# A change to a kernel

A Trainium2 kernel in Tile for eight cores. Each change is traced through the code before it is run; then its result is given, and at the end why.

## The inputs

From the reference program:

~~~python
kernel_name = 'mk_prb_d1_jaxref_r8_7fb352'
~~~

The reference program's inputs, by name, type and shape, before any split over the cores:

~~~text
L0_attn_x: bfloat16 [4, 1024, 128]
L0_attn_ln1_w: bfloat16 [128]
L0_attn_ln1_b: bfloat16 [128]
L0_attn_wqkv_w: bfloat16 [128, 384]
L0_attn_wg_w: bfloat16 [128, 128]
L0_attn_wo_w: bfloat16 [128, 128]
L0_attn_gn_w: bfloat16 [2]
L0_attn_gn_b: bfloat16 [2]
L0_attn_ln2_w: bfloat16 [128]
L0_attn_ln2_b: bfloat16 [128]
L0_attn_w1_w: bfloat16 [128, 128]
L0_attn_w1_b: bfloat16 [128]
L0_attn_w2_w: bfloat16 [128, 128]
L0_attn_w2_b: bfloat16 [128]
L0_ffn_Wfc_s: bfloat16 [128, 512]
L0_ffn_bfc_s: bfloat16 [512]
L0_ffn_Wproj_s: bfloat16 [512, 128]
L0_ffn_bproj_s: bfloat16 [128]
L0_ffn_Wr: bfloat16 [128, 8]
L0_ffn_Wfc: bfloat16 [8, 128, 512]
L0_ffn_bfc: bfloat16 [8, 512]
L0_ffn_Wproj: bfloat16 [8, 512, 128]
L0_ffn_bproj: bfloat16 [8, 128]
~~~

## The kernel

This version passes the check below.

~~~python
import numpy as np
import concourse.bass as bass
import concourse.tile as tile
from concourse import mybir
from concourse.libnrt import (
    PhysicalAddress,
    get_dma_mask_from_physical,
    logical_to_physical_core_id,
)
BF = mybir.dt.bfloat16
F32 = mybir.dt.float32
ALU = mybir.AluOpType
ACTF = mybir.ActivationFunctionType
P = 128
S = 1024
HALF = 512
NJ = 4
HD = 64
ROT = 32
EPS = 1e-5
NE = 8
def input_shard_spec():
    return {"L0_attn_x": (("core_a", "core_b"), "hbm", None)}
def _bf16(a):
    import ml_dtypes
    return np.ascontiguousarray(np.asarray(a, np.float32).astype(ml_dtypes.bfloat16))
def _tables():
    half = np.arange(0, ROT, 2, dtype=np.float64)
    inv = 1.0 / 10000.0 ** (half / ROT)
    t = np.arange(S, dtype=np.float64)
    fr = np.repeat(t[:, None] * inv, 2, axis=-1)
    sv = (half + 0.4 * ROT) / (1.4 * ROT)
    sc = sv[None, :] ** (((t - S // 2) / 512.0)[:, None])
    sc = np.concatenate([sc, sc], -1)
    cos, sin = np.cos(fr), np.sin(fr)
    sgn = np.where(np.arange(ROT) % 2 == 0, -1.0, 1.0)
    tab = np.zeros((2, P, 4, HALF), np.float64)
    for h in range(2):
        g = 1.0 - 2.0 ** (-5.0 - h)
        for w, (scale, dec) in enumerate(
            ((sc, g ** (t - HALF)), (1.0 / sc, g ** (HALF - t)))
        ):
            C = np.ones((S, HD))
            Sn = np.zeros((S, HD))
            C[:, :ROT] = cos * scale
            Sn[:, :ROT] = sin * scale * sgn
            C *= dec[:, None]
            Sn *= dec[:, None]
            for c in range(2):
                r = slice(c * HALF, (c + 1) * HALF)
                tab[c, h * HD : (h + 1) * HD, 2 * w] = C[r].T
                tab[c, h * HD : (h + 1) * HD, 2 * w + 1] = Sn[r].T
    bd = np.zeros((2, P, P))
    bd[1, :HD, :HD] = 1.0
    bd[1, HD:, HD:] = 1.0
    return np.concatenate([tab.reshape(2, P, 4 * HALF), bd], axis=2)
def _consts():
    ident = np.eye(P)
    tri = np.triu(np.ones((P, P)))
    return np.concatenate([ident, tri, np.ones((P, P))], 1)
def kernel(tc: tile.TileContext, ins: dict, outs: list) -> None:
    nc = tc.nc
    x = ins["L0_attn_x"]
    out = outs[0]
    A = lambda n: ins["L0_attn_" + n]
    M = lambda n: ins["L0_ffn_" + n]
    tab_d = nc.inline_tensor(_bf16(_tables()), name="rot_tab")
    con_d = nc.inline_tensor(_bf16(_consts()), name="con_tab")
    blk = np.zeros((P, P), np.float32)
    blk[:HD, :HD] = 1.0 / 256.0
    blk[HD:, HD:] = 1.0 / 256.0
    blk_d = nc.inline_tensor(blk, name="blk_tab")
    import contextlib
    with contextlib.ExitStack() as st:
        cp = st.enter_context(tc.tile_pool(name="cp", bufs=1))
        hp = st.enter_context(tc.tile_pool(name="hp", bufs=3))
        psf = st.enter_context(tc.psum_pool(name="psf", bufs=2))
        psp = st.enter_context(tc.psum_pool(name="psp", bufs=2))
        psa = st.enter_context(tc.psum_pool(name="psa", bufs=1))
        pst = st.enter_context(tc.psum_pool(name="pst", bufs=3))
        def T(shape, dt, name):
            return cp.tile(list(shape), dt, name=name)
        def at(shape, dt=F32):
            return pst.tile(list(shape), dt, name="at", tag="at")
        warm = T([P, HALF], BF, "warm")
        nc.vector.memset(warm[:], 0.0)
        xt = T([P, NJ, P], BF, "xt")
        nc.sync.dma_start(out=xt[:], in_=x[0].rearrange("(p j) d -> p j d", j=NJ))
        con = T([P, 3 * P], BF, "con")
        nc.scalar.dma_start(out=con[:], in_=con_d[:, :])
        ident = con[:, 0:P]
        tri = con[:, P : 2 * P]
        ones = con[:, 2 * P : 3 * P]
        def pcol(eng, ap, name):
            t = T([P, 1], BF, name)
            eng.dma_start(out=t[:], in_=ap.rearrange("(p o) -> p o", o=1))
            return t
        pid = nc.sync.partition_id()
        par = pid % 2
        wqkv = T([P, 3, 2, HD], BF, "wqkv")
        wq_v = A("wqkv_w").rearrange("p (h t d) -> p t h d", h=2, t=3)
        for h in range(2):
            nc.sync.dma_start(out=wqkv[:, :, h, :], in_=wq_v[:, :, h, :])
        wfs = T([P, 512], BF, "wfs")
        nc.scalar.dma_start(out=wfs[:], in_=M("Wfc_s")[:, :])
        bf_all = T([P, 9, 4], BF, "bf_all")
        nc.scalar.dma_start(out=bf_all[:, 8, :], in_=M("bfc_s").rearrange("(p c) -> p c", c=4))
        ln1w = pcol(nc.sync, A("ln1_w"), "ln1w")
        ln1b = pcol(nc.sync, A("ln1_b"), "ln1b")
        wr = T([P, NE], BF, "wr")
        nc.scalar.dma_start(out=wr[:], in_=M("Wr")[:, :])
        wps = T([P, 4, P], BF, "wps")
        nc.scalar.dma_start(out=wps[:], in_=M("Wproj_s").rearrange("(p c) d -> p c d", c=4))
        nc.scalar.dma_start(out=bf_all[:, 0:8, :], in_=M("bfc").rearrange("e (p c) -> p e c", c=4))
        tab = T([P, 4 * HALF + P], BF, "tab")
        nc.sync.dma_start(
            out=tab[:], in_=tab_d[bass.ds(par, 1), :, :].rearrange("a p f -> p (a f)")
        )
        wg = T([P, P], BF, "wg")
        nc.sync.dma_start(out=wg[:], in_=A("wg_w")[:, :])
        wf = T([P, NE, 512], BF, "wf")
        wp = T([P, NE, 4, P], BF, "wp")
        def load_experts(e0):
            nc.sync.dma_start(
                out=wf[:, e0 : e0 + 2, :], in_=M("Wfc")[e0 : e0 + 2].rearrange("e p f -> p e f")
            )
            nc.sync.dma_start(
                out=wp[:, e0 : e0 + 2, :, :].rearrange("p e c d -> p e (c d)"),
                in_=M("Wproj")[e0 : e0 + 2].rearrange("e (p c) d -> p e (c d)", c=4),
            )
        load_experts(0)
        gnw = T([P, 1], BF, "gnw")
        gnb = T([P, 1], BF, "gnb")
        for t, ap in ((gnw, A("gn_w")), (gnb, A("gn_b"))):
            for h in range(2):
                nc.sync.dma_start(
                    out=t[h * HD : (h + 1) * HD, :],
                    in_=ap[h : h + 1].partition_broadcast(HD),
                )
        wo = T([P, P], BF, "wo")
        nc.sync.dma_start(out=wo[:], in_=A("wo_w")[:, :])
        load_experts(2)
        blk_t = T([P, P], F32, "blk_t")
        nc.sync.dma_start(out=blk_t[:], in_=blk_d[:, :])
        load_experts(4)
        load_experts(6)
        w1 = T([P, P], BF, "w1")
        nc.sync.dma_start(out=w1[:], in_=A("w1_w")[:, :])
        ln2w = pcol(nc.sync, A("ln2_w"), "ln2w")
        ln2b = pcol(nc.sync, A("ln2_b"), "ln2b")
        w1b = pcol(nc.sync, A("w1_b"), "w1b")
        w2 = T([P, P], BF, "w2")
        nc.sync.dma_start(out=w2[:], in_=A("w2_w")[:, :])
        bo = T([10, P], BF, "bo")
        nc.sync.dma_start(out=bo[0:8, :], in_=M("bproj")[:, :])
        nc.sync.dma_start(out=bo[8:9, :], in_=M("bproj_s").rearrange("(o d) -> o d", o=1))
        nc.sync.dma_start(out=bo[9:10, :], in_=A("w2_b").rearrange("(o d) -> o d", o=1))
        s_snd = T([P, P], F32, "s_snd")
        s_rcv = T([P, P], F32, "s_rcv")
        g_snd = T([P, 2], F32, "g_snd")
        g_rcv = T([P, 2], F32, "g_rcv")
        fin = T([P, NJ, P], BF, "fin")
        gat = T([P, 8, NJ, P], BF, "gat")
        mhalf = T([P, NJ], F32, "mhalf")
        nc.gpsimd.memset(mhalf[:], -0.5)
        vz = T([P, NJ, 3, HD], BF, "vz")
        nc.vector.memset(vz[:, :, 1, :], 0.0)
        gT = T([10, HALF], BF, "gT")
        nc.vector.memset(gT[:], 1.0)
        cc = st.enter_context(
            tc.collective(
                replica_groups=[list(range(8))],
                shared_outs=[s_rcv[:], g_rcv[:], gat[:]],
                sems=4,
            )
        )
        def peer(arm, rank):
            base = arm.logical - arm.logical % 8
            src = int(arm) % 128
            dst = logical_to_physical_core_id(base + rank, arm.node_id_4, trn_type="TRN2")
            pa = PhysicalAddress.from_phys(dst, node_id=arm.node_id_4)
            return pa.pnc, pa.rid, get_dma_mask_from_physical(src, dst)
        def exchange(dst, src, sem):
            for arm in tc.SwitchCoreId([mybir.EngineType.Pool], n=128):
                pnc, rid, mask = peer(arm, (arm.logical % 8) ^ 1)
                cc.remote_dma(
                    dst, src, remote_sem=sem, pid=pnc, routing_id=rid, dma_engine_mask=mask
                )
                cc.wait_inc(sem, bin(mask).count("1"), acquire=[dst], expected_ns=1500)
        def ln_stats(src, name):
            st6 = T([P, NJ, 6], F32, name + "st")
            mv = T([P, NJ, 2], F32, name + "mv")
            for j in range(NJ):
                nc.vector.bn_stats(st6[:, j, :], src[:, j, :])
            for j in range(NJ):
                nc.vector.bn_aggr(mv[:, j, :], st6[:, j, :])
            return mv
        ET = mybir.EngineType
        st.enter_context(
            tc.manual_schedule(engines={ET.PE, ET.Activation, ET.DVE, ET.Pool})
        )
        V, G, ACT, PE = nc.vector, nc.gpsimd, nc.scalar, nc.tensor
        bc = lambda ap: ap.unsqueeze(2).broadcast_to([P, NJ, NE])
        jsl = lambda j: slice(j * P, (j + 1) * P)
        wps_t = at([P, HALF])
        for _ in range(7):
            PE.matmul(wps_t[:], lhsT=warm[:, 0:P], rhs=warm[:], start=True, stop=True)
        wact = T([P, 8], BF, "wact")
        ACT.activation(wact[:], warm[:, 0:8], ACTF.Gelu_apprx_tanh)
        mv = ln_stats(xt, "l1")
        mean, var = mv[:, :, 0], mv[:, :, 1]
        pw = T([P, 2, NJ], F32, "pw")
        rs = T([P, 2, NJ], F32, "rs")
        V.tensor_scalar(pw[:, 0, :], var, EPS, None, ALU.add)
        G.tensor_tensor(rs[:, 0, :], pw[:, 0, :], mhalf[:], ALU.pow)
        V.scalar_tensor_tensor(pw[:, 1, :], pw[:, 0, :], EPS, var, ALU.mult, ALU.add)
        G.tensor_tensor(rs[:, 1, :], pw[:, 1, :], mhalf[:], ALU.pow)
        ws = T([P, 2, 2, HD], BF, "ws")
        G.tensor_copy(ws[:, :, :, 0::2], wqkv[:, 0:2, :, 1::2])
        G.tensor_copy(ws[:, :, :, 1::2], wqkv[:, 0:2, :, 0::2])
        xTp = at([P, HALF], BF)
        for j in range(NJ):
            PE.transpose(xTp[:, jsl(j)], xt[:, j, :], ident)
        xT = T([P, HALF], BF, "xT")
        ACT.copy(xT[:], xTp[:])
        for _ in range(4):
            PE.matmul(wps_t[:], lhsT=warm[:, 0:P], rhs=warm[:], start=True, stop=True)
        xn = T([P, NJ, P], BF, "xn")
        h0 = T([P, NJ, P], BF, "h0")
        xnTp = at([P, HALF], BF)
        for j in range(NJ):
            V.tensor_scalar(
                xn[:, j, :], xt[:, j, :], mv[:, j, 0:1], rs[:, 0, j : j + 1], ALU.subtract, ALU.mult
            )
            PE.transpose(xnTp[:, jsl(j)], xn[:, j, :], ident)
        xnT = T([P, HALF], BF, "xnT")
        ACT.copy(xnT[:], xnTp[:])
        lp = at([P, 5, NE])
        for j in range(NJ):
            PE.matmul(lp[:, j, :], lhsT=xT[:, jsl(j)], rhs=wr[:], start=True, stop=True)
        PE.matmul(lp[:, 4, :], lhsT=ones, rhs=wr[:], start=True, stop=True)
        acc = psa.tile([P, NJ, P], F32, name="acc")
        units = [(e, c) for e in [8] + list(range(NE)) for c in range(4)]
        state = dict(k=0, macc=None, last=None)
        hid, prs = {}, {}
        gate = T([P, NJ, NE], F32, "gate")
        def finish_expert(e):
            tm = hp.tile([P, NJ, P], F32 if e == 0 else BF, name="tm", tag="tm" if e else "tm0")
            V.tensor_tensor(
                tm[:], prs[e][:], gate[:, :, e : e + 1].broadcast_to([P, NJ, P]), ALU.mult
            )
            if e == 0:
                state["macc"] = tm
            else:
                G.tensor_tensor(state["macc"][:], state["macc"][:], tm[:], ALU.add)
        def proj(k):
            e, c = units[k]
            if e == 8:
                dst, w, st_, sp_ = acc, wps, c == 0, False
            else:
                if c == 0:
                    prs[e] = psp.tile([P, NJ, P], F32, name="pr", tag="pr")
                dst, w, st_, sp_ = prs[e], wp[:, e], c == 0, c == 3
            for j in range(NJ):
                PE.matmul(
                    dst[:, j, :], lhsT=hid[k][:, jsl(j)], rhs=w[:, c, :],
                    start=st_ and j == 0, stop=sp_ and j == NJ - 1,
                )
            if e < NE - 1 and c == 3:
                finish_expert(e)
        def step(n=1):
            for _ in range(n):
                k = state["k"]
                if k >= len(units):
                    return
                state["k"] += 1
                e, c = units[k]
                f = psf.tile([P, HALF], F32, name="fc", tag="fc")
                lw = wfs[:, c::4] if e == 8 else wf[:, e, c::4]
                PE.matmul(f[:], lhsT=lw, rhs=xnT[:], start=True, stop=True)
                hid[k] = hp.tile([P, HALF], BF, name="hid", tag="hid")
                ACT.activation(hid[k][:], f[:], ACTF.Gelu_apprx_tanh, bias=bf_all[:, e, c : c + 1])
                if k >= 2:
                    proj(k - 2)
        lraw = T([P, 5, NE], F32, "lraw")
        lt = T([P, NJ, NE], F32, "lt")
        ld = T([P, NJ, NE], F32, "ld")
        L = T([P, NJ, NE], F32, "L")
        mx = T([P, NJ, 8], F32, "mx")
        ms = T([P, NJ], F32, "ms")
        dl = T([P, NJ, NE], F32, "dl")
        tg = T([P, NJ, NE], F32, "tg")
        mk = T([P, NJ, NE], F32, "mk")
        tg2 = T([P, NJ, NE], F32, "tg2")
        gbf = T([P, NJ, NE], BF, "gbf")
        step(1)
        hTp = at([P, HALF], BF)
        for j in range(NJ):
            V.tensor_scalar(
                h0[:, j, :], xt[:, j, :], mv[:, j, 0:1], rs[:, 1, j : j + 1], ALU.subtract, ALU.mult
            )
            PE.transpose(hTp[:, jsl(j)], h0[:, j, :], ident)
        V.tensor_copy(lraw[:], lp[:])
        V.tensor_tensor(lt[:], lraw[:, 4:5, :].broadcast_to([P, NJ, NE]), bc(mean), ALU.mult)
        hT = T([P, HALF], BF, "hT")
        V.tensor_scalar(
            hT[:].rearrange("d (p j) -> d j p", j=NJ),
            hTp[:].rearrange("d (j p) -> d j p", j=NJ),
            ln1w[:], ln1b[:], ALU.mult, ALU.add,
        )
        step(1)
        def qk_mm(t):
            a, b = at([P, HALF]), at([P, HALF])
            PE.matmul(a[:], lhsT=wqkv[:, t].rearrange("p h d -> p (h d)"), rhs=hT[:], start=True, stop=True)
            PE.matmul(b[:], lhsT=ws[:, t].rearrange("p h d -> p (h d)"), rhs=hT[:], start=True, stop=True)
            return a, b
        def rot(t, a, b):
            t1 = T([P, HALF], BF, f"t1_{t}")
            t2 = T([P, HALF], BF, f"t2_{t}")
            r = T([P, HALF], BF, f"rt_{t}")
            V.tensor_tensor(t1[:], a[:], tab[:, (2 * t) * HALF : (2 * t + 1) * HALF], ALU.mult)
            V.tensor_tensor(t2[:], b[:], tab[:, (2 * t + 1) * HALF : (2 * t + 2) * HALF], ALU.mult)
            V.tensor_tensor(r[:], t1[:], t2[:], ALU.add)
            return r
        ka, kb = qk_mm(1)
        V.tensor_tensor(ld[:], lraw[:, 0:NJ, :], lt[:], ALU.subtract)
        V.tensor_tensor(L[:], ld[:], bc(rs[:, 0, :]), ALU.mult)
        kT = rot(1, ka, kb)
        vp = at([P, NJ, 2, HD])
        for j in range(NJ):
            PE.matmul(
                vp[:, j].rearrange("p h d -> p (h d)"), lhsT=hT[:, jsl(j)],
                rhs=wqkv[:, 2].rearrange("p h d -> p (h d)"), start=True, stop=True,
            )
        ACT.copy(vz[:, :, 0::2, :], vp[:])
        step(1)
        qa, qb = qk_mm(0)
        step(1)
        ktp = at([P, NJ, P], BF)
        for j in range(NJ):
            PE.transpose(ktp[:, j, :], kT[:, jsl(j)], ident)
        kt = T([P, NJ, P], BF, "kt")
        ACT.copy(kt[:], ktp[:])
        qT = rot(0, qa, qb)
        for j in range(NJ):
            V.max(mx[:, j, :], L[:, j, :])
        V.tensor_tensor(ms[:], mx[:, :, 0], mx[:, :, 1], ALU.add)
        V.scalar_tensor_tensor(dl[:], L[:], 2.0, bc(ms[:]), ALU.mult, ALU.subtract)
        step(1)
        sp = at([P, NJ, P])
        for i in (3, 0, 1, 2):
            for j in range(i + 1):
                PE.matmul(
                    sp[:, i, :], lhsT=kt[:, j, :], rhs=vz[:, j, 0::2, :],
                    start=(j == 0), stop=(j == i),
                )
        V.tensor_copy(s_snd[:], sp[:, 3, :])
        exchange(s_rcv[:], s_snd[:], cc.sems[0])
        sm = T([P, 3, P], BF, "sm")
        V.memset(sm[:], 0.0)
        for h in range(2):
            hs = slice(h * HD, (h + 1) * HD)
            V.tensor_copy(sm[hs, :, hs], sp[hs, 0:3, hs])
        ACT.activation(tg[:], dl[:], ACTF.Tanh, scale=0.5)
        step(1)
        scs = [at([P, NJ, P]) for _ in range(2)]
        for i in range(NJ):
            for h in range(2):
                hs = slice(h * HD, (h + 1) * HD)
                PE.matmul(scs[h][:, i, :], lhsT=kT[hs, jsl(i)], rhs=qT[hs, jsl(i)], start=True, stop=True)
        Pm = T([P, 2, NJ, P], BF, "Pm")
        for h in range(2):
            V.tensor_tensor(Pm[:, h], scs[h][:], tri.unsqueeze(1).broadcast_to([P, NJ, P]), ALU.mult)
        V.tensor_tensor(mk[:], L[:], bc(mx[:, :, 1]), ALU.is_ge)
        V.tensor_scalar(tg2[:], tg[:], 0.5, 0.5, ALU.mult, ALU.add)
        step(1)
        gp = at([P, HALF])
        PE.matmul(gp[:], lhsT=wg[:], rhs=hT[:], start=True, stop=True)
        th = T([P, HALF], F32, "th")
        ACT.activation(th[:], gp[:], ACTF.Tanh, scale=0.5)
        gs = T([P, HALF], F32, "gs")
        ACT.copy(gs[:], gp[:])
        u = T([P, HALF], F32, "u")
        ACT.activation(u[:], th[:], ACTF.Square, scale=-1.0, bias=1.0)
        u4 = T([P, HALF], F32, "u4")
        G.tensor_scalar(u4[:], u[:], 4.0, None, ALU.add)
        s0 = T([P, P], BF, "s0")
        V.tensor_tensor(s0[:], s_rcv[:], tab[:, 4 * HALF : 4 * HALF + P], ALU.mult)
        V.tensor_tensor(gate[:], tg2[:], mk[:], ALU.mult)
        V.tensor_copy(gbf[:], gate[:])
        step(1)
        rp = at([P, HALF])
        vf = vz[:].rearrange("p j t d -> p j (t d)")
        for j in range(NJ):
            for h in range(2):
                PE.matmul(
                    rp[:, jsl(j)], lhsT=vf[:, j, h * HD : h * HD + P], rhs=Pm[:, h, j, :],
                    start=(h == 0 and j == 0), stop=False,
                )
            if j > 0:
                PE.matmul(rp[:, jsl(j)], lhsT=sm[:, j - 1, :], rhs=qT[:, jsl(j)], start=False, stop=False)
        step(1)
        PE.matmul(rp[:], lhsT=s0[:], rhs=qT[:], start=False, stop=True)
        gst = T([P, 6], F32, "gst")
        V.bn_stats(gst[:], rp[:])
        V.tensor_tensor(g_snd[:, 0:1], gst[:, 1:2], gst[:, 4:5], ALU.add)
        gq1 = T([P, 2], F32, "gq1")
        V.tensor_tensor(gq1[:], gst[:, 1:5:3], gst[:, 1:5:3], ALU.mult)
        gq2 = T([P, 2], F32, "gq2")
        V.scalar_tensor_tensor(gq2[:], gst[:, 2:6:3], 1.0 / 256.0, gq1[:], ALU.mult, ALU.add)
        V.tensor_tensor(g_snd[:, 1:2], gq2[:, 0:1], gq2[:, 1:2], ALU.add)
        step(1)
        gps = at([P, 2])
        PE.matmul(gps[:], lhsT=blk_t[:], rhs=g_snd[:], start=True, stop=False)
        step(1)
        exchange(g_rcv[:], g_snd[:], cc.sems[1])
        wob = T([P, P], BF, "wob")
        V.tensor_scalar(wob[:], wo[:], gnb[:], None, ALU.mult)
        wow = T([P, P], F32, "wow")
        V.tensor_scalar(wow[:], wo[:], gnw[:], None, ALU.mult)
        ru = T([P, HALF], F32, "ru")
        mt = T([P, HALF], F32, "mt")
        mish = T([P, HALF], BF, "mish")
        def mish_part(j):
            V.reciprocal(ru[:, jsl(j)], u4[:, jsl(j)])
            G.tensor_scalar(mt[:, jsl(j)], ru[:, jsl(j)], 8.0, -1.0, ALU.mult, ALU.add)
            G.tensor_tensor(mish[:, jsl(j)], mt[:, jsl(j)], gs[:, jsl(j)], ALU.mult)
        mish_part(0)
        step(2)
        PE.matmul(gps[:], lhsT=blk_t[:], rhs=g_rcv[:], start=False, stop=True)
        gg = T([P, 2], F32, "gg")
        V.tensor_copy(gg[:], gps[:])
        gm2 = T([P, 1], F32, "gm2")
        V.tensor_tensor(gm2[:], gg[:, 0:1], gg[:, 0:1], ALU.mult)
        gv = T([P, 1], F32, "gv")
        V.scalar_tensor_tensor(gv[:], gg[:, 1:2], EPS, gm2[:], ALU.add, ALU.subtract)
        grs = T([P, 1], F32, "grs")
        G.tensor_tensor(grs[:], gv[:], mhalf[:, 0:1], ALU.pow)
        mish_part(1)
        mish_part(2)
        step(2)
        mish_part(3)
        woa = T([P, P], BF, "woa")
        V.tensor_scalar(woa[:], wow[:], grs[:], None, ALU.mult)
        yT = T([P, HALF], BF, "yT")
        yp = at([P, NJ, P])
        for j in range(NJ):
            PE.matmul(yp[:, j, :], lhsT=ident, rhs=xn[:, j, :], start=(j == 0), stop=False)
        step(2)
        V.scalar_tensor_tensor(yT[:], rp[:], gg[:, 0:1], mish[:], ALU.subtract, ALU.mult)
        for j in range(NJ):
            PE.matmul(yp[:, j, :], lhsT=mish[:, j::NJ], rhs=wob[:], start=False, stop=False)
        step(1)
        for j in range(NJ):
            PE.matmul(yp[:, j, :], lhsT=yT[:, j::NJ], rhs=woa[:], start=False, stop=(j == NJ - 1))
        step(2)
        gTp = at([NE, HALF], BF)
        for j in range(NJ):
            PE.transpose(gTp[:, jsl(j)], gbf[:, j, :], ident)
        mv2 = ln_stats(yp, "l2")
        v2e = T([P, NJ], F32, "v2e")
        V.tensor_scalar(v2e[:], mv2[:, :, 1], EPS, None, ALU.add)
        r2 = T([P, NJ], F32, "r2")
        G.tensor_tensor(r2[:], v2e[:], mhalf[:], ALU.pow)
        y = T([P, NJ, P], F32, "y")
        V.tensor_copy(gT[0:NE, :], gTp[:])
        V.tensor_tensor(y[:], yp[:], xt[:], ALU.add)
        step(2)
        for j in range(NJ):
            PE.matmul(acc[:, j, :], lhsT=gT[:, jsl(j)], rhs=bo[:], start=False, stop=(j == NJ - 1))
        step(2)
        z0 = T([P, NJ, P], BF, "z0")
        zTp = at([P, HALF], BF)
        for j in range(NJ):
            V.tensor_scalar(
                z0[:, j, :], yp[:, j, :], mv2[:, j, 0:1], r2[:, j : j + 1], ALU.subtract, ALU.mult
            )
        G.tensor_tensor(y[:], state["macc"][:], y[:], ALU.add)
        state["macc"] = y
        step(2)
        for j in range(NJ):
            PE.transpose(zTp[:, jsl(j)], z0[:, j, :], ident)
        zT = T([P, HALF], BF, "zT")
        V.tensor_scalar(zT[:], zTp[:], ln2w[:], ln2b[:], ALU.mult, ALU.add)
        step(2)
        fp = at([P, HALF])
        PE.matmul(fp[:], lhsT=w1[:], rhs=zT[:], start=True, stop=True)
        step(36)
        ge = T([P, HALF], BF, "ge")
        ACT.activation(ge[:], fp[:], ACTF.Gelu, bias=w1b[:])
        proj(34)
        proj(35)
        accs = T([P, NJ, P], F32, "accs")
        V.tensor_tensor(accs[:], acc[:], state["macc"][:], ALU.add)
        base = T([P, NJ, P], F32, "base")
        for j in range(NJ):
            V.scalar_tensor_tensor(
                base[:, j, :], prs[7][:, j, :], gate[:, j, NE - 1 : NE], accs[:, j, :], ALU.mult, ALU.add
            )
        wo2 = at([P, NJ, P])
        for i in range(2):
            js = slice(2 * i, 2 * i + 2)
            for j in (2 * i, 2 * i + 1):
                PE.matmul(wo2[:, j, :], lhsT=ge[:, jsl(j)], rhs=w2[:], start=True, stop=True)
            V.tensor_tensor(fin[:, js, :], wo2[:, js, :], base[:, js, :], ALU.add)
        ov = out.rearrange("b s d -> (b s) d").rearrange("(r p j) d -> p r j d", r=8, j=NJ)
        for arm in tc.SwitchCoreId([mybir.EngineType.Pool, mybir.EngineType.SP], n=128):
            me = arm.logical % 8
            if me != 0:
                pnc, rid, mask = peer(arm, 0)
                for i in range(2):
                    js = slice(2 * i, 2 * i + 2)
                    cc.remote_dma(
                        gat[:, me, js, :], fin[:, js, :], remote_sem=cc.sems[2 + i],
                        pid=pnc, routing_id=rid, dma_engine_mask=mask,
                    )
            else:
                n = sum(bin(peer_mask(arm, r)).count("1") for r in range(1, 8))
                nc.sync.dma_start(out=ov[:, 0], in_=fin[:])
                for i in range(2):
                    js = slice(2 * i, 2 * i + 2)
                    cc.wait_inc(cc.sems[2 + i], n, acquire=[gat[:, :, js, :]], expected_ns=1500)
                    nc.sync.dma_start(out=ov[:, 1:8, js, :], in_=gat[:, 1:8, js, :])
def peer_mask(arm, rank):
    base = arm.logical - arm.logical % 8
    src = logical_to_physical_core_id(base + rank, arm.node_id_4, trn_type="TRN2")
    return get_dma_mask_from_physical(src, int(arm) % 128)
~~~

## The check

Each version is built for the chip and then run in the instruction-level simulator with its race detector on. The run must end, and the outputs must be finite and agree with the reference within bounds. A version can fail by a data race, a semaphore race, a deadlock, NaN or inf, wrong values, a read of memory that it has not written, or a refusal by the build. The simulator fills memory that was never written with NaN and refuses most reads of bytes that still belong to an earlier tile. Tile gives a tile its slot at its first write; tiles of one tag take their slots in the order in which the code first writes them, while other ready work may be reordered; a deadlock over slots is found when the kernel is built. The race detector takes semaphore waits and drains, with what follows from them, as order. Queue order serves between TensorE's matmuls and transposes, except in the row-tile case below; on another engine it does not order a compute instruction's write after an earlier compute instruction's read, whatever the distance. It also counts as data races, when nothing orders them, two engines on one PSUM bank and 32-partition quadrant, reads included; two matmuls from different row tiles of one tiling mode into one bank and quadrant; and two Pool instructions in which different Q7 cores both read or both write the same 16 partitions, the cores being counted from each operand's start partition. A wait on an engine's compute instruction covers its earlier compute instructions. Most reads of SBUF or PSUM bytes last written under another tensor's name are refused, padding included.

## Change 1, to the kernel above

~~~diff
--- before.py
+++ after.py
@@ -73,7 +73,7 @@
     import contextlib
     with contextlib.ExitStack() as st:
         cp = st.enter_context(tc.tile_pool(name="cp", bufs=1))
-        hp = st.enter_context(tc.tile_pool(name="hp", bufs=3))
+        hp = st.enter_context(tc.tile_pool(name="hp", bufs=4))
         psf = st.enter_context(tc.psum_pool(name="psf", bufs=2))
         psp = st.enter_context(tc.psum_pool(name="psp", bufs=2))
         psa = st.enter_context(tc.psum_pool(name="psa", bufs=1))
@@ -167,6 +167,8 @@
         nc.vector.memset(vz[:, :, 1, :], 0.0)
         gT = T([10, HALF], BF, "gT")
         nc.vector.memset(gT[:], 1.0)
+        sm = T([P, 3, P], BF, "sm")
+        nc.vector.memset(sm[:], 0.0)
         cc = st.enter_context(
             tc.collective(
                 replica_groups=[list(range(8))],
@@ -241,10 +243,14 @@
         PE.matmul(lp[:, 4, :], lhsT=ones, rhs=wr[:], start=True, stop=True)
         acc = psa.tile([P, NJ, P], F32, name="acc")
         units = [(e, c) for e in [8] + list(range(NE)) for c in range(4)]
-        state = dict(k=0, macc=None, last=None)
+        state = dict(k=0, macc=None, gated=False)
         hid, prs = {}, {}
         gate = T([P, NJ, NE], F32, "gate")
+        pend = []
         def finish_expert(e):
+            if not state["gated"]:
+                pend.append(e)
+                return
             tm = hp.tile([P, NJ, P], F32 if e == 0 else BF, name="tm", tag="tm" if e else "tm0")
             V.tensor_tensor(
                 tm[:], prs[e][:], gate[:, :, e : e + 1].broadcast_to([P, NJ, P]), ALU.mult
@@ -309,6 +315,9 @@
             ln1w[:], ln1b[:], ALU.mult, ALU.add,
         )
         step(1)
+        wps_2 = psp.tile([P, HALF], F32, name="pr", tag="pr")
+        for _ in range(2):
+            PE.matmul(wps_2[:], lhsT=warm[:, 0:P], rhs=warm[:], start=True, stop=True)
         def qk_mm(t):
             a, b = at([P, HALF]), at([P, HALF])
             PE.matmul(a[:], lhsT=wqkv[:, t].rearrange("p h d -> p (h d)"), rhs=hT[:], start=True, stop=True)
@@ -320,11 +329,12 @@
             r = T([P, HALF], BF, f"rt_{t}")
             V.tensor_tensor(t1[:], a[:], tab[:, (2 * t) * HALF : (2 * t + 1) * HALF], ALU.mult)
             V.tensor_tensor(t2[:], b[:], tab[:, (2 * t + 1) * HALF : (2 * t + 2) * HALF], ALU.mult)
+            if t == 1:
+                V.tensor_tensor(ld[:], lraw[:, 0:NJ, :], lt[:], ALU.subtract)
             V.tensor_tensor(r[:], t1[:], t2[:], ALU.add)
             return r
+        step(1)
         ka, kb = qk_mm(1)
-        V.tensor_tensor(ld[:], lraw[:, 0:NJ, :], lt[:], ALU.subtract)
-        V.tensor_tensor(L[:], ld[:], bc(rs[:, 0, :]), ALU.mult)
         kT = rot(1, ka, kb)
         vp = at([P, NJ, 2, HD])
         for j in range(NJ):
@@ -333,19 +343,21 @@
                 rhs=wqkv[:, 2].rearrange("p h d -> p (h d)"), start=True, stop=True,
             )
         ACT.copy(vz[:, :, 0::2, :], vp[:])
+        gp = psp.tile([P, HALF], F32, name="pr", tag="pr")
+        PE.matmul(gp[:], lhsT=wg[:], rhs=hT[:], start=True, stop=True)
         step(1)
         qa, qb = qk_mm(0)
+        qT = rot(0, qa, qb)
+        th = T([P, HALF], F32, "th")
+        ACT.activation(th[:], gp[:], ACTF.Tanh, scale=0.5)
         step(1)
         ktp = at([P, NJ, P], BF)
         for j in range(NJ):
             PE.transpose(ktp[:, j, :], kT[:, jsl(j)], ident)
         kt = T([P, NJ, P], BF, "kt")
         ACT.copy(kt[:], ktp[:])
-        qT = rot(0, qa, qb)
-        for j in range(NJ):
-            V.max(mx[:, j, :], L[:, j, :])
-        V.tensor_tensor(ms[:], mx[:, :, 0], mx[:, :, 1], ALU.add)
-        V.scalar_tensor_tensor(dl[:], L[:], 2.0, bc(ms[:]), ALU.mult, ALU.subtract)
+        gs = T([P, HALF], F32, "gs")
+        ACT.copy(gs[:], gp[:])
         step(1)
         sp = at([P, NJ, P])
         for i in (3, 0, 1, 2):
@@ -354,14 +366,10 @@
                     sp[:, i, :], lhsT=kt[:, j, :], rhs=vz[:, j, 0::2, :],
                     start=(j == 0), stop=(j == i),
                 )
+        u = T([P, HALF], F32, "u")
+        ACT.activation(u[:], th[:], ACTF.Square, scale=-1.0, bias=1.0)
         V.tensor_copy(s_snd[:], sp[:, 3, :])
         exchange(s_rcv[:], s_snd[:], cc.sems[0])
-        sm = T([P, 3, P], BF, "sm")
-        V.memset(sm[:], 0.0)
-        for h in range(2):
-            hs = slice(h * HD, (h + 1) * HD)
-            V.tensor_copy(sm[hs, :, hs], sp[hs, 0:3, hs])
-        ACT.activation(tg[:], dl[:], ACTF.Tanh, scale=0.5)
         step(1)
         scs = [at([P, NJ, P]) for _ in range(2)]
         for i in range(NJ):
@@ -370,25 +378,22 @@
                 PE.matmul(scs[h][:, i, :], lhsT=kT[hs, jsl(i)], rhs=qT[hs, jsl(i)], start=True, stop=True)
         Pm = T([P, 2, NJ, P], BF, "Pm")
         for h in range(2):
+            hs = slice(h * HD, (h + 1) * HD)
+            V.tensor_copy(sm[hs, :, hs], sp[hs, 0:3, hs])
+        V.tensor_tensor(L[:], ld[:], bc(rs[:, 0, :]), ALU.mult)
+        for h in range(2):
             V.tensor_tensor(Pm[:, h], scs[h][:], tri.unsqueeze(1).broadcast_to([P, NJ, P]), ALU.mult)
-        V.tensor_tensor(mk[:], L[:], bc(mx[:, :, 1]), ALU.is_ge)
-        V.tensor_scalar(tg2[:], tg[:], 0.5, 0.5, ALU.mult, ALU.add)
-        step(1)
-        gp = at([P, HALF])
-        PE.matmul(gp[:], lhsT=wg[:], rhs=hT[:], start=True, stop=True)
-        th = T([P, HALF], F32, "th")
-        ACT.activation(th[:], gp[:], ACTF.Tanh, scale=0.5)
-        gs = T([P, HALF], F32, "gs")
-        ACT.copy(gs[:], gp[:])
-        u = T([P, HALF], F32, "u")
-        ACT.activation(u[:], th[:], ACTF.Square, scale=-1.0, bias=1.0)
+        step(2)
+        for j in range(NJ):
+            V.max(mx[:, j, :], L[:, j, :])
         u4 = T([P, HALF], F32, "u4")
-        G.tensor_scalar(u4[:], u[:], 4.0, None, ALU.add)
+        V.tensor_scalar(u4[:], u[:], 4.0, None, ALU.add)
+        V.tensor_tensor(ms[:], mx[:, :, 0], mx[:, :, 1], ALU.add)
         s0 = T([P, P], BF, "s0")
         V.tensor_tensor(s0[:], s_rcv[:], tab[:, 4 * HALF : 4 * HALF + P], ALU.mult)
-        V.tensor_tensor(gate[:], tg2[:], mk[:], ALU.mult)
-        V.tensor_copy(gbf[:], gate[:])
-        step(1)
+        V.scalar_tensor_tensor(dl[:], L[:], 2.0, bc(ms[:]), ALU.mult, ALU.subtract)
+        ACT.activation(tg[:], dl[:], ACTF.Tanh, scale=0.5)
+        V.tensor_tensor(mk[:], L[:], bc(mx[:, :, 1]), ALU.is_ge)
         rp = at([P, HALF])
         vf = vz[:].rearrange("p j t d -> p j (t d)")
         for j in range(NJ):
@@ -399,34 +404,40 @@
                 )
             if j > 0:
                 PE.matmul(rp[:, jsl(j)], lhsT=sm[:, j - 1, :], rhs=qT[:, jsl(j)], start=False, stop=False)
-        step(1)
         PE.matmul(rp[:], lhsT=s0[:], rhs=qT[:], start=False, stop=True)
+        step(1)
         gst = T([P, 6], F32, "gst")
         V.bn_stats(gst[:], rp[:])
+        V.tensor_scalar(tg2[:], tg[:], 0.5, 0.5, ALU.mult, ALU.add)
         V.tensor_tensor(g_snd[:, 0:1], gst[:, 1:2], gst[:, 4:5], ALU.add)
         gq1 = T([P, 2], F32, "gq1")
         V.tensor_tensor(gq1[:], gst[:, 1:5:3], gst[:, 1:5:3], ALU.mult)
+        V.tensor_tensor(gate[:], tg2[:], mk[:], ALU.mult)
         gq2 = T([P, 2], F32, "gq2")
         V.scalar_tensor_tensor(gq2[:], gst[:, 2:6:3], 1.0 / 256.0, gq1[:], ALU.mult, ALU.add)
+        V.tensor_copy(gbf[:], gate[:])
         V.tensor_tensor(g_snd[:, 1:2], gq2[:, 0:1], gq2[:, 1:2], ALU.add)
-        step(1)
-        gps = at([P, 2])
-        PE.matmul(gps[:], lhsT=blk_t[:], rhs=g_snd[:], start=True, stop=False)
-        step(1)
         exchange(g_rcv[:], g_snd[:], cc.sems[1])
+        state["gated"] = True
+        for e in pend:
+            finish_expert(e)
         wob = T([P, P], BF, "wob")
-        V.tensor_scalar(wob[:], wo[:], gnb[:], None, ALU.mult)
         wow = T([P, P], F32, "wow")
-        V.tensor_scalar(wow[:], wo[:], gnw[:], None, ALU.mult)
         ru = T([P, HALF], F32, "ru")
         mt = T([P, HALF], F32, "mt")
         mish = T([P, HALF], BF, "mish")
+        def recip_part(j):
+            V.reciprocal(ru[:, jsl(j)], u4[:, jsl(j)])
         def mish_part(j):
-            V.reciprocal(ru[:, jsl(j)], u4[:, jsl(j)])
             G.tensor_scalar(mt[:, jsl(j)], ru[:, jsl(j)], 8.0, -1.0, ALU.mult, ALU.add)
             G.tensor_tensor(mish[:, jsl(j)], mt[:, jsl(j)], gs[:, jsl(j)], ALU.mult)
-        mish_part(0)
+        step(1)
+        recip_part(0)
+        step(1)
+        recip_part(1)
         step(2)
+        gps = at([P, 2])
+        PE.matmul(gps[:], lhsT=blk_t[:], rhs=g_snd[:], start=True, stop=False)
         PE.matmul(gps[:], lhsT=blk_t[:], rhs=g_rcv[:], start=False, stop=True)
         gg = T([P, 2], F32, "gg")
         V.tensor_copy(gg[:], gps[:])
@@ -436,39 +447,42 @@
         V.scalar_tensor_tensor(gv[:], gg[:, 1:2], EPS, gm2[:], ALU.add, ALU.subtract)
         grs = T([P, 1], F32, "grs")
         G.tensor_tensor(grs[:], gv[:], mhalf[:, 0:1], ALU.pow)
+        mish_part(0)
         mish_part(1)
+        recip_part(2)
+        recip_part(3)
         mish_part(2)
-        step(2)
         mish_part(3)
+        V.tensor_scalar(wob[:], wo[:], gnb[:], None, ALU.mult)
+        V.tensor_scalar(wow[:], wo[:], gnw[:], None, ALU.mult)
         woa = T([P, P], BF, "woa")
         V.tensor_scalar(woa[:], wow[:], grs[:], None, ALU.mult)
         yT = T([P, HALF], BF, "yT")
         yp = at([P, NJ, P])
         for j in range(NJ):
             PE.matmul(yp[:, j, :], lhsT=ident, rhs=xn[:, j, :], start=(j == 0), stop=False)
+        step(3)
+        V.scalar_tensor_tensor(yT[:], rp[:], gg[:, 0:1], mish[:], ALU.subtract, ALU.mult)
         step(2)
-        V.scalar_tensor_tensor(yT[:], rp[:], gg[:, 0:1], mish[:], ALU.subtract, ALU.mult)
         for j in range(NJ):
             PE.matmul(yp[:, j, :], lhsT=mish[:, j::NJ], rhs=wob[:], start=False, stop=False)
-        step(1)
         for j in range(NJ):
             PE.matmul(yp[:, j, :], lhsT=yT[:, j::NJ], rhs=woa[:], start=False, stop=(j == NJ - 1))
-        step(2)
-        gTp = at([NE, HALF], BF)
-        for j in range(NJ):
-            PE.transpose(gTp[:, jsl(j)], gbf[:, j, :], ident)
         mv2 = ln_stats(yp, "l2")
         v2e = T([P, NJ], F32, "v2e")
         V.tensor_scalar(v2e[:], mv2[:, :, 1], EPS, None, ALU.add)
         r2 = T([P, NJ], F32, "r2")
         G.tensor_tensor(r2[:], v2e[:], mhalf[:], ALU.pow)
+        step(2)
+        gTp = at([NE, HALF], BF)
+        for j in range(NJ):
+            PE.transpose(gTp[:, jsl(j)], gbf[:, j, :], ident)
         y = T([P, NJ, P], F32, "y")
         V.tensor_copy(gT[0:NE, :], gTp[:])
         V.tensor_tensor(y[:], yp[:], xt[:], ALU.add)
         step(2)
         for j in range(NJ):
             PE.matmul(acc[:, j, :], lhsT=gT[:, jsl(j)], rhs=bo[:], start=False, stop=(j == NJ - 1))
-        step(2)
         z0 = T([P, NJ, P], BF, "z0")
         zTp = at([P, HALF], BF)
         for j in range(NJ):
@@ -477,7 +491,7 @@
             )
         G.tensor_tensor(y[:], state["macc"][:], y[:], ALU.add)
         state["macc"] = y
-        step(2)
+        step(3)
         for j in range(NJ):
             PE.transpose(zTp[:, jsl(j)], z0[:, j, :], ident)
         zT = T([P, HALF], BF, "zT")
~~~

### Trace

1. The hunks in order.
 a. `hp` goes from 3 to 4 buffers (tags `hid`, `tm`, `tm0`).
 b. `sm` and its memset move up, before the collective.
 c. `state` loses `last` and gains `gated`; `finish_expert` queues into `pend` while not gated.
 d. `wps_2`, a `pr` tile, takes two warm matmuls.
 e. `ld` moves into `rot(1)`; a `step(1)` precedes `qk_mm(1)`; the old `ld` and `L` lines go.
 f. `gp` becomes a `pr` tile, written earlier; `qT`, `th`, `gs`, `u` move up.
 g. `mx`, `ms`, `dl`, `tg`, `mk`, `L` and the `sm` copies move down; `u4` goes from Pool to Vector.
 h. The `s0` matmul closes `rp` at once; `tg2`, `gate`, `gbf` interleave with the statistics; `gps` moves after the second exchange; `pend` is flushed.
 i. Reciprocals split from `mish_part`; `wob`, `wow` move down; several `step` counts change; `gTp` follows `r2`.

2. Space. `hid` and `tm` rows are 512 × 2 = 1 KiB and the `tm0` row is 2 KiB, so one more buffer of each adds 4 KiB per partition. The large tiles `wf`, `wp`, `gat` are 8 KiB each; no sum near 208 KiB can arise. PSUM stays at 2+2+1+3 = 8 banks, because `wps_2` and `gp` are [P,512] F32, 2 KiB, as `pr` was.

3. `sm`. `nc.vector.memset(sm[:], 0.0)` precedes `V.tensor_copy(sm[hs, :, hs], sp[hs, 0:3, hs])`, which precedes `lhsT=sm[:, j - 1, :]`. The off-diagonal blocks therefore hold zeros and the diagonal blocks hold `sp`. `sp` is complete, since its matmuls precede `s_snd`.

4. Count of steps before `gated`. The calls give k=0 (before `hTp`), 1 (after `hT`), 2 (before `qk_mm(1)`), 3 (after `gp`), 4 (after `rot(0)`), 5 (before `sp`), 6 (after the exchange), 7 and 8 (`step(2)`), 9 (after the `s0` matmul). `proj(k - 2)` has reached `proj(7)`, which is unit (e=0, c=3). So `pend` is [0], nothing else. Could `finish_expert(0)` read `gate` unwritten? `state["gated"] = True` comes after `V.tensor_tensor(gate[:], tg2[:], mk[:], ALU.mult)`; the flush follows it on the same engine with Tile's dependency. The flushed call does not append to `pend`, since `gated` is true.

5. `pr` slots, two of them. First writes in code order: `wps_2`, `gp`, `prs[0]` (`proj(4)` at k=6), `prs[1]` (`proj(8)` at k=10), `prs[2]` (`proj(12)` at k=14). `prs[0]` needs `wps_2` gone; it has only TensorE writes and no reader, so it is released after them. `prs[1]` needs `gp` gone; its readers `th` and `gs` are on ScalarE before k=5. `prs[2]` needs the multiply of expert 0, issued at the flush, before k=10. `prs[3]` (`proj(16)`, k=18) needs `finish_expert(1)`, issued with `proj(11)` at k=13. The last, `prs[7]` at `proj(32)`, needs expert 5, finished at `proj(27)`. Every release lies earlier in the manual order, so no slot cycle arises from the deferral.

6. `at` slots, three. Order: `wps_t`, `xTp`, `xnTp`, `lp`, `hTp`, `ka`, `kb`, `vp`, `qa`, `qb`, `ktp`, `sp`, two `scs`, `rp`, `gps`, `yp`, `gTp`, `zTp`, `fp`, `wo2`. The tightest place is the `scs` pair beside a live `sp`: three live. Is a slot free for the pair? `qa`, `qb` were read by `rot(0)` and `ktp` by `ACT.copy(kt[:], ktp[:])`, all earlier. `rp` then needs `sp`; the moved `sm` copies stand before `rp`'s matmuls and wait for nothing later. `gps` needs `scs[0]` and `yp` needs `scs[1]`, both read by `Pm`. `gTp` needs one of the three slots free; the last read of `rp` is the `yT` line, ahead of `gTp`. `fp` needs one slot free; `yp` is last read by `z0`, ahead of `fp`. No cycle.

7. `gp` early. Its operands are `wg` (loaded by DMA) and `hT`, written before `qk_mm(1)`. The read order `th`, `gs`, then `u` from `th` holds. ScalarE alone reads `gp` after the single matmul stops, so no third engine shares its bank while `gp` is live.

8. Router chain. `ld` reads `lraw` and `lt`, both written before `hT`. `L` reads `ld` and `rs[:, 0, :]`. Then `mx`, `ms`, `dl`, `tg`, `mk`, `tg2`, `gate`, `gbf` each follow their inputs; `tg` on ScalarE precedes `tg2` on Vector. Nothing reads `L` between its old and new places except these lines, which moved after it.

9. First exchange. Does the early `s0` matmul make a hang? Vector's `s0` waits for `s_rcv`, which Pool's `cc.wait_inc` acquires; that depends on the partner's `s_snd`, which needs only `sp`. `s_snd` precedes everything that waits for `s_rcv` on each engine: Vector's `s0`, TensorE's closing `rp` matmul, and ScalarE's `tg` through `dl`. The dependence between partners runs one way in time, so no loop.

10. `rp` group. Only j=0, h=0 carries `start`; the Trainium skill's PSUM page says this clears the bits over the whole bank, so the first write to each other column range overwrites. The closing matmul adds `s0` over all columns. The `step` calls write other banks, so removing one changes no sum.

11. Second exchange and `gps`. Both halves of `g_snd` are written by Vector before `exchange`. TensorE's later read of `g_snd` and the DMA's read are two reads. The two `gps` matmuls run together, `start=True` then `start=False`, into one bank, with `g_rcv` acquired before the second. No write of `g_snd` or second send into `g_rcv` follows. Semaphores stay `sems[0]` and `sems[1]`, one increment set each.

12. `u4` on Vector. `V.tensor_scalar(u4[:], u[:], 4.0, None, ALU.add)` is SBUF F32 to SBUF F32 with an immediate, legal there. `u` is written on ScalarE before. `recip_part(0..3)` each precede the matching `mish_part`: parts 0 and 1 before `gg`, parts 2 and 3 before `mish_part(2)`. Pool's `grs` waits on Vector's `gv`, and Vector's `woa` waits on `grs`; recip 2 and 3 lie before `woa`, so Pool and Vector do not wait in a circle. All Pool operands start at partition 0, so the Q7 cores keep their own partitions.

13. Tail. `wob` and `wow` precede `woa` and the `yp` matmuls that use them. `yT` needs all four `mish` parts, already issued. The `gT`/`bo` matmuls add to `acc` long after `proj(0)` started it (k=2) and `proj(3)` closed expert 8 (k=5). `step(36)` still runs every remaining unit; `proj(34)` and `proj(35)` follow it.

14. `macc`. Expert 0 sets it at the flush; `finish_expert(1)` at k=13 adds to it on Pool. `G.tensor_tensor(y[:], state["macc"][:], y[:], ALU.add)` folds what has accumulated and later experts add to `y`. Each of 0 to 6 enters once and expert 7 through `base`.

15. Weighing. No fault is found in data, slots, semaphores or legality. The riskiest new access is the sharing of the two `pr` slots by `wps_2`, `gp` and an expert left unread; it closes because `pend` is flushed before k=10 and `prs[2]` is first written only at k=14. The forecast is a pass; what remains is chance of a hidden scheduling or detector rule.

Verdict before the run: it passes the check (chance of passing: 89 in 100).

### Result

The version passed the check.

## Why change 1 passed

A near version read memory that it had not written, or went out of bounds:

~~~text
concourse.bass_interp.WorkerFailure: Worker process crashed during simulation: 5 (exit code 1), 6 (exit code 1)
Worker 5 raised RuntimeError: Attempt to read data for sbuf tensor gate_253 (id: 50) accessed memory that's uninitialized
(The other workers' errors are in this exception's `raised`, and on stderr.)
~~~

From that version to this one:

~~~diff
--- before.py
+++ after.py
@@ -244,8 +244,12 @@
         acc = psa.tile([P, NJ, P], F32, name="acc")
         units = [(e, c) for e in [8] + list(range(NE)) for c in range(4)]
-        state = dict(k=0, macc=None, last=None)
+        state = dict(k=0, macc=None, gated=False)
         hid, prs = {}, {}
         gate = T([P, NJ, NE], F32, "gate")
+        pend = []
         def finish_expert(e):
+            if not state["gated"]:
+                pend.append(e)
+                return
             tm = hp.tile([P, NJ, P], F32 if e == 0 else BF, name="tm", tag="tm" if e else "tm0")
             V.tensor_tensor(
@@ -415,4 +419,7 @@
         V.tensor_tensor(g_snd[:, 1:2], gq2[:, 0:1], gq2[:, 1:2], ALU.add)
         exchange(g_rcv[:], g_snd[:], cc.sems[1])
+        state["gated"] = True
+        for e in pend:
+            finish_expert(e)
         wob = T([P, P], BF, "wob")
         wow = T([P, P], F32, "wow")
~~~

The exposed read is `gate[:, :, e : e + 1]` in `finish_expert(0)`. Ten steps, k=0 to 9, now run before `gate` is written. The last is the `step(1)` just after the closing `rp` matmul. At k=9 it calls `proj(7)`, unit (0, 3), and so `finish_expert(0)`.

The first write of `gate`, `V.tensor_tensor(gate[:], tg2[:], mk[:], ALU.mult)`, stands after that step on the same Vector queue. The near version lacks both the `gated` test and the flush. Its multiply is therefore traced ahead of the only write, and Tile has no earlier write to order it after. Its message names `gate_253` as uninitialized. It does not name the instruction, but this multiply is the only read of `gate` that the code places ahead of the write.

Here `if not state["gated"]:` puts 0 into `pend`. `state["gated"] = True` and the loop come after the write of `gate`, so the multiply depends on it. `pend` is exactly [0], flushed before k=10, and `prs[2]`, which takes the slot of `prs[0]`, is first written at k=14.

In the earlier passing kernel, `gate` was written before k=7, two steps ahead of `proj(7)`. The rule comes from the message and the check: bytes must be written before they are read, and a write later in the code cannot serve an earlier read.

The trace in hindsight. The forecast was right. Step 4 decided it: it counted k=0 to 9, reached `proj(7)` as unit (0, 3), found `pend` equal to [0], and closed the read of `gate` on the position of the flush. Step 5 closed the cost of the deferral: `prs[0]` is held until the flush, before k=10, and `prs[2]` comes at k=14. Those counts hold when recomputed, as do the `at` order in step 6 and the 4 KiB in step 2.

No step's conclusion is false here. The words "Pool's `cc.wait_inc`" in step 9 are loose: the call only declares the count and runs nothing on Pool, and it is Vector's read of `s_rcv`, the buffer in `acquire`, that waits for it. The pass settles the doubt over a hidden scheduling or detector rule for this simulator run only; a run on a chip was not run. No step rested on left-out lines.

To carry over. When pipeline steps are added ahead of a producer that has moved later, recount which step first triggers each consumer. If the consumer is deferred, also check that the flush follows the producer's write and precedes the reuse of the buffer slot it holds.
